# A change to a kernel

A Trainium2 kernel in raw Bass. Each change is traced through the code before it is run; then its result is given, and at the end why.

## The inputs

From the reference program:

~~~python
kernel_name = 'mk_xattn_seq_d4_seqx_r8_858b66'
~~~

The reference program's inputs, by name, type and shape:

~~~text
x: float32 [1, 1024, 128]
ctx_1024: float32 [1, 6404, 128]
mask_1x1xSxS_bk0: bool [1, 1, 1024, 1024]
L0_xattn_attn_norm_w: float32 [128]
L0_xattn_to_qkv_w: float32 [128, 3072]
L0_xattn_to_out_w: float32 [1024, 128]
L0_xattn_persist_mem: float32 [16, 16, 64]
L0_xattn_mem_pool_norm_w: float32 [128]
L0_xattn_to_mem_tokens_w: float32 [128, 128]
L0_xattn_ff_norm_w: float32 [128]
L0_xattn_ff_w1: float32 [128, 682]
L0_xattn_ff_b1: float32 [682]
L0_xattn_ff_w2: float32 [341, 128]
L0_xattn_ff_b2: float32 [128]
L1_xattn_Wq: float32 [128, 128]
L1_xattn_bq: float32 [128]
L1_xattn_Wk: float32 [128, 128]
L1_xattn_bk: float32 [128]
L1_xattn_Wv: float32 [128, 128]
L1_xattn_bv: float32 [128]
L1_xattn_Wo: float32 [128, 128]
L1_xattn_bo: float32 [128]
L1_xattn_W1: float32 [128, 512]
L1_xattn_b1: float32 [512]
L1_xattn_W2: float32 [512, 128]
L1_xattn_b2: float32 [128]
L2_xattn_Wq: float32 [128, 128]
L2_xattn_Wk: float32 [128, 128]
L2_xattn_Wv: float32 [128, 128]
L2_xattn_Wo: float32 [128, 128]
L2_xattn_bo: float32 [128]
L2_xattn_ln_gamma: float32 [128]
L2_xattn_ln_beta: float32 [128]
L3_xattn_sa_wq: float32 [128, 128]
L3_xattn_sa_bq: float32 [128]
L3_xattn_sa_wk: float32 [128, 128]
L3_xattn_sa_bk: float32 [128]
L3_xattn_sa_wv: float32 [128, 128]
L3_xattn_sa_bv: float32 [128]
L3_xattn_sa_wo: float32 [128, 128]
L3_xattn_sa_bo: float32 [128]
L3_xattn_ca_wq: float32 [128, 128]
L3_xattn_ca_bq: float32 [128]
L3_xattn_ca_wk: float32 [128, 128]
L3_xattn_ca_bk: float32 [128]
L3_xattn_ca_wv: float32 [128, 128]
L3_xattn_ca_bv: float32 [128]
L3_xattn_ca_wo: float32 [128, 128]
L3_xattn_ca_bo: float32 [128]
L3_xattn_ff_w1: float32 [128, 512]
L3_xattn_ff_b1: float32 [512]
L3_xattn_ff_w2: float32 [512, 128]
L3_xattn_ff_b2: float32 [128]
L3_xattn_ln1_g: float32 [128]
L3_xattn_ln1_b: float32 [128]
L3_xattn_ln2_g: float32 [128]
L3_xattn_ln2_b: float32 [128]
L3_xattn_ln3_g: float32 [128]
L3_xattn_ln3_b: float32 [128]
~~~

## The kernel

This version passes the check below. Parts that the changes do not touch are left out, as marked.

~~~python
from contextlib import ExitStack
import numpy as np
import concourse.bass as bass
from concourse import mybir
F32 = mybir.dt.float32
BF16 = mybir.dt.bfloat16
U8 = mybir.dt.uint8
ACT = mybir.ActivationFunctionType
ALU = mybir.AluOpType
AX = mybir.AxisListType
P = 128
N = 1024
C = 128
H = 16
HD = C // H
M = 6404
TPI = 4
NPART = 3
NTILE = -(-M // P)
LAST_KEYS = M - (NTILE - 1) * P
CHUNK = 512
NCHUNK = -(-M // CHUNK)
K_RUNS = (3, 2, 1)
NTERM = sum(K_RUNS)
RUN_ROW = [1 + HD * sum(K_RUNS[:p]) for p in range(NPART)]
NR = 1 + NTERM * HD
VC = 3 * HD + 1
QT = N // P
HALF = 512
KRING = 3
KEY_DMAS = 16 * NPART
WV = HD + 1
# ... lines 33 to 44 stand in the diff
SCALE = 1.0 / np.sqrt(np.float32(HD))
DH = 64
SEG = 64
NEX = 32
WK = NEX + P
DFF = 341
FFT = [(0, 128), (128, 128), (256, 85)]
FF = 512
RMS_EPS = 1.1920929e-07
LN_EPS = 1e-05
# ... lines 55 to 63 left out
class Core:
    def __init__(self, nc, ctx):
        self.nc = nc
        self.ctx = ctx
        self.count = 0
# ... lines 69 to 75 left out
    def name(self, text):
        self.count += 1
        return f"{text}_{self.count}"
def scope_tools(k, ctx):
    nc = k.nc
    def sb(text, shape, dt=F32):
        return ctx.enter_context(nc.sbuf_tensor(k.name(text), shape, dt))
    def ps(text, shape):
        return ctx.enter_context(nc.psum_tensor(k.name(text), shape, F32))
    def sem(text):
        k.phase_sems.append(ctx.enter_context(nc.semaphore(k.name(text))))
        return k.phase_sems[-1]
# ... lines 88 to 98 left out
def linear(k, pieces, evacuate, on="vector", beside=None, beside_vector=None):
    nc = k.nc
    with ExitStack() as ctx:
        sb, ps, sem = scope_tools(k, ctx)
# ... lines 103 to 108 left out
        def _(pe):
            for n, (rows, cols, pairs) in enumerate(pieces):
                if n >= 4:
                    pe.wait_ge(bank_free, base + n - 3)
                for i, (w, a) in enumerate(pairs):
                    mm = pe.matmul(banks[n % 4][0:rows, 0:cols], w, a, start=(i == 0), stop=(i == len(pairs) - 1))
                mm.then_inc(product_ready, 1)
        def take(eng):
            for n, (rows, cols, _) in enumerate(pieces):
                eng.wait_ge(product_ready, base + n + 1)
                evacuate(eng, n, banks[n % 4][0:rows, 0:cols]).then_inc(bank_free, 1)
# ... lines 120 to 138 left out
        _, _, sem = scope_tools(k, ctx)
# ... lines 140 to 160 left out
def rms_norm(k, x, w, out, squares, root, n=N):
    nc = k.nc
    width = min(n, HALF)
    parts = range(n // width)
    with ExitStack() as ctx:
        _, ps, sem = scope_tools(k, ctx)
        bank = [ps("mean", [P, HALF]) for _ in parts]
# ... lines 168 to 179 left out
        def _(act):
            for c in parts:
                act.activation(cols(squares, c, width), cols(x, c, width), ACT.Square).then_inc(squared, 1)
# ... lines 183 to 187 left out
        def _(dve):
            for c in parts:
                dve.wait_ge(root_ready, c + 1)
                dve.reciprocal(cols(root, c, width), cols(root, c, width)).then_inc(inverted, 1)
# ... lines 192 to 194 left out
def layer_norm(k, x, g, b, out, centred, root, beside=None):
    nc = k.nc
    with ExitStack() as ctx:
        sb, ps, sem = scope_tools(k, ctx)
        bank = [ps("mean", [P, HALF]) for _ in range(2)]
# ... lines 200 to 214 left out
        def _(pe):
            for c in range(2):
                pe.matmul(bank[c][:], k.mean_w[:], cols(x, c), start=True, stop=True).then_inc(mean_ready, 1)
# ... lines 218 to 233 left out
        def _(dve):
            for c in range(2):
                dve.wait_ge(mean_ready, c + 1)
                dve.tensor_tensor(cols(centred, c), cols(x, c), bank[c][:], ALU.subtract).then_inc(centred_ready, 1)
# ... lines 238 to 243 left out
def load_everything(k, d):
    nc = k.nc
    sb, _, _ = scope_tools(k, k.ctx)
# ... lines 247 to 252 left out
    k.ident_b = sb("ident_b", [P, P], BF16)
# ... lines 254 to 257 left out
    with ExitStack() as ctx:
        _, _, sem = scope_tools(k, ctx)
# ... lines 260 to 269 left out
        def _(dve):
# ... lines 271 to 274 left out
            dve.tensor_copy(k.ident_b[:], k.ident[:]).then_inc(constant, 1)
# ... lines 276 to 293 left out
    sb, _, _ = scope_tools(k, k.ctx)
# ... lines 295 to 298 left out
        sb, _, _ = scope_tools(k, lctx)
# ... lines 300 to 310 left out
        sb, _, _ = scope_tools(k, lctx)
# ... lines 312 to 355 left out
        sb, ps, sem = scope_tools(k, ctx)
# ... lines 357 to 391 left out
def windowed_attention(k, qp, kp, v_tok, v_ext, mask):
    nc = k.nc
    with ExitStack() as ctx:
        sb, ps, sem = scope_tools(k, ctx)
# ... lines 396 to 400 left out
        pr = sb("probs", [P, QT, WK])
        pn = sb("probs_normed", [P, 2, QT, WK])
        nmax = sb("neg_max", [P, 2, QT])
# ... lines 404 to 407 left out
        scores_ready = sem("scores_ready")
        masked_ready = sem("masked_ready")
        max_ready = sem("max_ready")
        exp_ready = sem("exp_ready")
# ... lines 412 to 419 left out
        def _(pe):
            def scores(h):
# ... lines 422 to 424 left out
                for t in range(QT):
                    q = qp[r, h // 2, P * t:P * (t + 1)]
                    mm = pe.matmul(score[:, t, 0:WK], q, kp[r, h // 2, t, :], start=True, stop=True)
                mm.then_inc(scores_ready, 1)
            def turn(h, c):
# ... lines 430 to 433 left out
                for t in range(4):
                    pe.transpose(pt_tok[:, P * t:P * (t + 1)], pn[:, h % 2, 4 * c + t, NEX:WK], k.ident[:])
                    mm = pe.transpose(pt_ext[0:NEX, P * t:P * (t + 1)], pn[:, h % 2, 4 * c + t, 0:NEX], k.ident[:])
                mm.then_inc(turned, 1)
            def values(h, c):
                rows = slice(DH * (h % 2), DH * (h % 2 + 1))
# ... lines 440 to 514 left out
        sb, _, _ = scope_tools(k, lctx)
# ... lines 516 to 543 left out
        sb, ps, sem = scope_tools(k, ctx)
        bank = [ps("q_product", [P, HALF]) for _ in range(2)]
# ... lines 546 to 590 left out
def key_value_terms(k, src, tk, ni, wk, bk, wv, bv_row, k_parts, vb, qb, q_parts,
# ... lines 592 to 594 left out
    with ExitStack() as ctx:
        sb, ps, sem = scope_tools(k, ctx)
# ... lines 597 to 647 left out
        def _(pe):
            for c in range(ni):
# ... lines 650 to 654 left out
                for t in range(TPI):
                    o = cw * c + tk * t
                    mm = pe.matmul(vps[c % 2][0:tk, C * t:C * (t + 1)], src[:, o:o + tk], wv, start=True, stop=True)
# ... lines 658 to 725 left out
def clear_self_rows(k, kb, qb):
    with ExitStack() as ctx:
        _, _, sem = scope_tools(k, ctx)
        cleared = sem("cleared")
# ... lines 730 to 735 left out
def self_attention(k, tk, ni, kb, qb, vb, k_parts, o_raw, mask):
# ... lines 737 to 739 left out
    with ExitStack() as ctx:
        sb, ps, sem = scope_tools(k, ctx)
        sc_bank = [ps("scores", [P, HALF]) for _ in range(2)]
        mx_bank = [ps("max_scores", [P, 2, HALF]) for _ in range(2)]
        acc = ps("values_sum", [P, HALF])
        small = ps("small", [P, HALF])
        pr = sb("probs", [P, 2 * TPI, HALF])
        pr_low = sb("probs_low", [P, 2 * TPI, HALF], BF16)
        mx = sb("chunk_max", [P, 2 * ni * QT])
        nmax = sb("neg_max", [P, QT], BF16)
        keys_loaded = sem("keys_loaded")
        scores_ready = sem("scores_ready")
        exp_ready = sem("exp_ready")
        low_pool = sem("low_pool")
        low_dve = sem("low_dve")
        tile_used = sem("tile_used")
        max_scores = sem("max_scores")
        max_taken = sem("max_taken")
        head_max = sem("head_max")
# ... lines 759 to 784 left out
        def _(sp):
            def load(h, at):
                for p, run_length in enumerate(K_RUNS):
                    rows = RUN_ROW[p]
                    sp.dma_start(kb[rows:rows + HD * run_length, bass.ds(at, nk)],
                                 k_parts[bass.ds(h, 1), 0:run_length].rearrange("o p d n -> (o p d) n"))\
                      .then_inc(keys_loaded, 16)
            for h in range(KRING):
                load(h, h * nk)
                sp.wait_ge(keys_loaded, KEY_DMAS * (h + 1))
            with sp.Fori(KRING, H) as h:
                at = sp.snap((h % KRING) * nk)
                scored = sp.snap((h - KRING + 1) * (2 * TPI * ni))
                sp.wait_ge(scores_ready, scored)
                load(h, at)
            sp.wait_ge(keys_loaded, KEY_DMAS * H)
        @block.tensor
        def _(pe):
            def max_chunk(h, i, n0, units):
                kof = pe.snap((h % KRING) * nk + i * cw)
                qof = pe.snap(h * N)
                for u in units:
                    n = n0 + u
                    if not (isinstance(n, int) and n < 2):
                        pe.wait_ge(max_taken, n - 1)
                    for v in range(2):
                        t = 2 * u + v
                        out = mx_bank[u % 2][:, v, 0:cw]
                        mm = pe.matmul(out, qb[:, bass.ds(qof + t * P, P)], kb[:, bass.ds(kof, cw)],
                                       start=True, stop=False)
                        mm = pe.matmul(out, k.ident_b[:], mask[0][:, bass.ds(i * cw + t * nk, cw)],
                                       start=False, stop=True)
                    mm.then_inc(max_scores, 1)
            def values(tile, slot, first_tile=False, last_tile=False):
# ... lines 819 to 822 left out
                for t in range(QT):
                    half = 2 * slot + t // 4
# ... lines 825 to 828 left out
                    mm = pe.matmul(out, pr_low[0:tk, half, a:a + P], v, start=False, stop=last_tile,
                                   skip_group_check=True)
                mm.then_inc(tile_used, 1)
            def turn_max(h, part):
                pe.wait_ge(head_max, h + 1)
                if not (isinstance(h, int) and h == 0 and part == 0):
                    pe.wait_ge(max_in_q, 2 * h + part)
                for t in range(4):
                    mm = pe.matmul(small[0:1, P * t:P * (t + 1)], nmax[:, 4 * part + t:4 * part + t + 1], k.ident_b[:],
                                   start=True, stop=True)
                mm.then_inc(max_turned, 1)
            def body(h, i, first, last, ahead):
# ... lines 841 to 845 left out
                for j in range(TPI):
                    for c in range(2):
                        n = 2 * TPI * g + 2 * j + c
                        if not (isinstance(n, int) and n < 2):
                            pe.wait_ge(exp_ready, n - 1)
                        mm = pe.matmul(sc_bank[c][0:tk, :], kb[:, bass.ds(kof + j * tk, tk)],
                                       qb[:, bass.ds(qof + c * HALF, HALF)], start=True, stop=False)
                        mm = pe.matmul(sc_bank[c][0:tk, :], k.ident_b[:],
                                       mask[1][:, bass.ds((i * TPI + j) * N + c * HALF, HALF)],
                                       start=False, stop=True)
                        mm.then_inc(scores_ready, 1)
                    if ahead and not (last and ends(h)):
                        if last:
                            if j == 0:
                                pe.wait_ge(keys_loaded, KEY_DMAS * (h + 3))
# ... lines 861 to 871 left out
            pe.wait_ge(keys_loaded, KEY_DMAS)
# ... lines 873 to 875 left out
            pe.wait_ge(keys_loaded, KEY_DMAS * 2)
# ... lines 877 to 883 left out
        def _(act):
# ... lines 885 to 888 left out
            def body(h, i, first, last, ahead):
                g = h * ni + i
                g = g if isinstance(g, int) else act.snap(g)
                for j in range(TPI):
                    tile = TPI * g + j
                    for c in range(2):
                        act.wait_ge(scores_ready, 2 * TPI * g + 2 * j + c + 1)
                        if c == 0 and not (isinstance(tile, int) and tile < TPI):
                            act.wait_ge(tile_used, tile - TPI + 1)
                        act.activation(pr[0:tk, 2 * j + c, :], sc_bank[c][0:tk, :], ACT.Exp).then_inc(exp_ready, 1)
# ... lines 899 to 904 left out
        def _(pool):
            def body(h, i, first, last, ahead):
# ... lines 907 to 909 left out
                for j in range(TPI):
                    pool.wait_ge(exp_ready, 2 * TPI * g + 2 * j + 1)
# ... lines 912 to 915 left out
        def _(dve):
            def take_max(n, slot, i, u):
                dve.wait_ge(max_scores, n + 1)
                dve.tensor_reduce(mx[:, bass.ds(slot * (ni * QT) + i * QT + 2 * u, 2)], mx_bank[u % 2][:, :, 0:cw],
                                  AX.X, ALU.max).then_inc(max_taken, 1)
            def head_maximum(h, taken):
                dve.wait_ge(max_taken, taken)
                if not (isinstance(h, int) and h == 0):
                    dve.wait_ge(max_turned, 2 * h)
                slot = h % 2 if isinstance(h, int) else dve.snap(h % 2)
                dve.tensor_reduce(nmax[:], mx[:, bass.ds(slot * (ni * QT), ni * QT)].rearrange("p (i t) -> p t i", t=QT),
                                  AX.X, ALU.max, negate=True).then_inc(head_max, 1)
            def take_acc(h):
                dve.wait_ge(tile_used, (h + 1) * (TPI * ni))
                copy = dve.tensor_copy(o_raw[:, bass.ds(h * (QT * VC), QT * VC)], acc[:, 0:QT * VC])
                copy.then_inc(acc_taken, 1)
            def low_part(tiles_before, slot, of_last_head=False):
                dve.wait_ge(exp_ready, 2 * tiles_before + 2)
                if of_last_head:
                    half, a = 2 * slot, HALF // 2
                    dve.tensor_tensor(pr_low[0:tk, half, a:HALF], pr[0:tk, half, a:HALF], high(half, a, HALF),
                                      ALU.subtract)
                half = 2 * slot + 1
                dve.tensor_tensor(pr_low[0:tk, half, 0:HALF], pr[0:tk, half, 0:HALF], high(half, 0, HALF),
                                  ALU.subtract).then_inc(low_dve, 1)
            def body(h, i, first, last, ahead):
# ... lines 942 to 945 left out
                for j in range(TPI):
# ... lines 947 to 950 left out
                    if ahead and not (last and ends(h)):
                        hm, im = (h + 2, 0) if last else (h + 1, i + 1)
                        slot = hm % 2 if isinstance(hm, int) else dve.snap(hm % 2)
# ... lines 954 to 963 left out
def normalised_output(k, o_raw, out_t, any_key):
    nc = k.nc
    with ExitStack() as lctx:
        sb, _, _ = scope_tools(k, lctx)
# ... lines 968 to 972 left out
        seen = any_key[:].unsqueeze(1).to_broadcast([P, H, QT])
# ... lines 974 to 981 left out
        with ExitStack() as ctx:
            _, ps, sem = scope_tools(k, ctx)
            bank = [ps("turned", [P, HALF]) for _ in range(2)]
            turned = sem("turned")
            copied = sem("copied")
# ... lines 987 to 993 left out
            def _(act):
                for c in range(2):
                    act.wait_ge(turned, 4 * (c + 1))
                    act.activation(cols(out_t, c), bank[c][:], ACT.Copy).then_inc(copied, 1)
def head_rows(half):
    return slice(64 * half, 64 * half + KROWS)
def score_rows(half):
    return slice(64 * half, 64 * half + KROWS + 1)
def key_terms(k, wk, bk, kb, qb, q_parts, k_parts):
    nc = k.nc
    with ExitStack() as ctx:
        sb, ps, sem = scope_tools(k, ctx)
        bank = [ps("k_product", [P, CHUNK]) for _ in range(3)]
# ... lines 1007 to 1017 left out
        def width(c):
            return min(CHUNK, M - CHUNK * c)
        @block.gpsimd
        def _(pool):
            for half in range(2):
                pool.memset(kb[64 * half + 32:64 * half + 64, :].bitcast(F32), PAIR_OF_ONES).then_inc(ones, 1)
            pool.wait_ge(ones, 2)
        @block.tensor
        def _(pe):
            for c in range(NCHUNK):
                if c >= 3:
                    pe.wait_ge(rest_ready, c - 2)
                pe.matmul(bank[c % 3][:, 0:width(c)], wk, k.ctx_t[:, CHUNK * c:CHUNK * c + width(c)],
                          start=True, stop=True).then_inc(product, 1)
        @block.scalar
        def _(act):
            def middle_part(c):
                act.wait_ge(rest_ready, c + 1)
                act.activation(part[:, 1, c % 3, 0:width(c)], rest[:, c % 3, 0:width(c)], ACT.Copy).then_inc(middle, 1)
            for c in range(NCHUNK):
                act.wait_ge(product, c + 1)
                if c >= 3:
                    act.wait_ge(stored[c % 3], 16 * NPART * (c // 3))
                src = bank[c % 3][:, 0:width(c)]
                if bk is None:
                    act.activation(part[:, 0, c % 3, 0:width(c)], src, ACT.Copy).then_inc(high, 1)
                else:
                    act.activation(part[:, 0, c % 3, 0:width(c)], src, ACT.Identity, bias=bk).then_inc(high, 1)
                if c >= 1:
                    middle_part(c - 1)
            middle_part(NCHUNK - 1)
        @block.vector
        def _(dve):
            def low_part(c):
                dve.wait_ge(middle, c + 1)
                dve.tensor_tensor(part[:, 2, c % 3, 0:width(c)], rest[:, c % 3, 0:width(c)],
                                  part[:, 1, c % 3, 0:width(c)], ALU.subtract).then_inc(low, 1)
            for c in range(NCHUNK):
# ... lines 1056 to 1058 left out
                src, first = bank[c % 3][:, 0:width(c)], part[:, 0, c % 3, 0:width(c)]
                if bk is None:
                    dve.tensor_tensor(rest[:, c % 3, 0:width(c)], src, first, ALU.subtract).then_inc(rest_ready, 1)
                else:
                    dve.scalar_tensor_tensor(out=rest[:, c % 3, 0:width(c)], in0=src, scalar=bk, in1=first,
# ... lines 1064 to 1066 left out
            low_part(NCHUNK - 1)
        @block.sync
        def _(sp):
            for half in range(2):
                for p in range(NPART):
                    for r in range(K_RUNS[p]):
                        row = 64 * half + FIRST_ROW[p] + HD * r
                        sp.dma_start(qb[row:row + HD, 0:H * HALF].rearrange("r (h n) -> r h n", h=H),
                                     q_parts[:, p, :, HALF * half:HALF * (half + 1)].rearrange("h d n -> d h n"))\
                          .then_inc(fetched, 16)
            for c in range(NCHUNK):
                sp.wait_ge(high, c + 1)
                sp.wait_ge(middle, c + 1)
                sp.wait_ge(low, c + 1)
                for p in range(NPART):
                    sp.dma_start(k_parts[:, p, :, CHUNK * c:CHUNK * c + width(c)], part[:, p, c % 3, 0:width(c)])\
                      .then_inc(stored[c % 3], 16)
# ... lines 1084 to 1111 stand in the diff
        sb, ps, sem = scope_tools(k, ctx)
        sc = ps("scores", [P, 3, HALF])
        mxb = ps("max_scores", [P, 2, 2, CHUNK])
        acc = ps("values_sum", [P, HALF])
# ... lines 1116 to 1121 stand in the diff
        v_ones = sem("v_ones")
        keys_loaded = [sem("keys_loaded") for _ in range(KRING)]
# ... lines 1124 to 1138 stand in the diff
        @block.sync
        def _(sp):
            def load_keys(h):
                for half in range(2):
                    for p, run_length in enumerate(K_RUNS):
                        row = 64 * half + FIRST_ROW[p]
                        sp.dma_start(keys(slice(row, row + HD * run_length), h, 0, M),
# ... lines 1146 to 1159 stand in the diff
            load_keys(0)
            load_keys(1)
            max_rows(0)
# ... lines 1163 to 1169 stand in the diff
                if h + 1 < H:
                    max_rows(h + 1)
            store_values(H - 1)
            for b in range(2):
# ... lines 1174 to 1191 stand in the diff
                if c < NCHUNK - 1:
                    for t in range(4):
                        o = CHUNK * c + P * t
                        mm = pe.matmul(sc[:, c % 3, P * t:P * (t + 1)], k.ctx_t[:, o:o + P], wv, start=True, stop=True)
                else:
                    o = CHUNK * c
                    for t in range(2):
                        pe.matmul(sc[:, c % 3, P * t:P * (t + 1)], k.ctx_t[:, o + P * t:o + P * (t + 1)], wv,
                                  start=True, stop=True)
                    for half in range(2):
# ... lines 1202 to 1254 stand in the diff
                values(i)
        @block.scalar
        def _(act):
            def place(dst_rows, t0, count, src):
                return act.activation(vb[dst_rows, :, t0:t0 + count, 0:HD].rearrange("p h t d -> p t h d"),
                                      src.rearrange("p (t h d) -> p t h d", t=count, h=H), ACT.Copy)
            for c in range(NCHUNK - 1):
                act.wait_ge(v_product, c + 1)
                place(slice(0, P), 4 * c, 4, sc[:, c % 3, :]).then_inc(v_copied, 1)
            c = NCHUNK - 1
            act.wait_ge(v_product, NCHUNK)
            place(slice(0, P), 4 * c, 2, sc[:, c % 3, 0:2 * P])
# ... lines 1267 to 1296 stand in the diff
                dve.wait_ge(tile_used, NTILE * (h + 1))
                if h >= 2:
# ... lines 1299 to 1314 stand in the diff
        sb, _, sem = scope_tools(k, ctx)
        sums = sb("sums", [P, N])
        totals = sb("totals", [P, N])
        fetched = [sem("fetched") for _ in range(4)]
        inverted = sem("inverted")
        scaled = sem("scaled")
        block = open_phase(k, ctx)
        @block.sync
        def _(sp):
            for b in range(4):
                sp.dma_start(cols(totals, b, QBLOCK),
                             o_whole[:, 32 * b + HD:32 * b + WV, :].to_broadcast([H, HD, QBLOCK])).then_inc(fetched[b], 16)
                sp.dma_start(cols(sums, b, QBLOCK), o_whole[:, 32 * b:32 * b + HD, :]).then_inc(fetched[b], 16)
        @block.vector
        def _(dve):
# ... lines 1330 to 1332 left out
            for b in range(4):
# ... lines 1334 to 1336 left out
                if bv is not None:
# ... lines 1338 to 1340 left out
    sb, _, _ = scope_tools(k, ctx)
# ... lines 1342 to 1348 left out
        sb, _, _ = scope_tools(k, lctx)
# ... lines 1350 to 1356 left out
        linear(k, [(P, HALF, [(w2[:, g, :], hid[:, g, HALF * c:HALF * (c + 1)]) for g in range(FF // P)])
                   for c in range(2)],
               lambda e, n, b: e.scalar_tensor_tensor(out=cols(k.x, n), in0=b, scalar=b2, in1=cols(k.x, n),
                                                      op0=ALU.add, op1=ALU.add))
def project_residual(k, o_t, w, b):
    linear(k, halves(P, w, o_t), lambda e, n, bank: e.scalar_tensor_tensor(
        out=cols(k.x, n), in0=bank, scalar=b, in1=cols(k.x, n), op0=ALU.add, op1=ALU.add))
def program(nc, d, out):
    with ExitStack() as ctx:
        k = Core(nc, ctx)
# ... lines 1367 to 1373 stand in the diff
        sb, _, _ = scope_tools(k, ctx)
        kb = k.key_ring
        qb = k.queries
        hn = sb("normed", [P, N])
        o_t = hn
        def attend(prefix, src, w, bq, bk, bv, then=lambda: None):
            with ExitStack() as c2:
# ... lines 1381 to 1387 stand in the diff
        with ExitStack() as c2:
            weights = []
            attend("L1_xattn_", k.x, ("Wq", "Wk", "Wv"), v["L1_xattn_bq"], v["L1_xattn_bk"], v["L1_xattn_bv"],
                   then=lambda: weights.append(load_ffn(k, c2, "ff1", d["ff_w1_1"], d["ff_b1_1"], d["ff_w2_1"])))
            project_residual(k, o_t, k.w["L1_xattn_Wo"], v["L1_xattn_bo"])
            ffn(k, k.x, weights[0], v["L1_xattn_b2"], gelu=True)
        attend("L2_xattn_", k.x, ("Wq", "Wk", "Wv"), None, None, None)
        project_residual(k, o_t, k.w["L2_xattn_Wo"], v["L2_xattn_bo"])
        with ExitStack() as c2:
# ... lines 1397 to 1416 left out
            vb = s2("values", [P, H, QT, VC], BF16)
            o_raw = s2("o_raw", [P, H * QT * VC])
            clear_self_rows(k, kb, qb)
            query_terms(k, hn, k.w["L3_xattn_sa_wq"], v["L3_xattn_sa_bq"], q_parts)
            key_value_terms(k, hn, P, 2, k.w["L3_xattn_sa_wk"], v["L3_xattn_sa_bk"], k.w["L3_xattn_sa_wv"],
                            d["bv_sa"], k_self, vb, qb, q_parts,
                            beside_vector=lambda dve: dve.tensor_reduce(any_key[:], bytes_qk[:], AX.X, ALU.max))
            self_attention(k, P, 2, kb, qb, vb, k_self, o_raw, (m_qk, m_kq))
# ... lines 1425 to 1430 left out
        with ExitStack() as c2:
            weights = []
            attend("L3_xattn_", hn, ("ca_wq", "ca_wk", "ca_wv"), v["L3_xattn_ca_bq"], v["L3_xattn_ca_bk"], v["L3_xattn_ca_bv"],
                   then=lambda: weights.append(load_ffn(k, c2, "ff3", d["ff_w1_3"], d["ff_b1_3"], d["ff_w2_3"])))
# ... lines 1435 to 1501 left out
~~~

## The check

Each version is built for the chip and then run in the instruction-level simulator with its race detector on. The run must end, and the outputs must be finite and agree with the reference within bounds. A version can fail by a data race, a semaphore race, a deadlock, NaN or inf, wrong values, a read of memory that it has not written, or a refusal by the build. The simulator fills memory that was never written with NaN and refuses most reads of bytes that still belong to an earlier tile.

## Change 1, to the kernel above

~~~diff
--- before.py
+++ after.py
@@ -33,12 +33,22 @@
 KROWS = NTERM * HD
 FIRST_ROW = [HD * sum(K_RUNS[:p]) for p in range(NPART)]
 HEAD_SLOTS = 2 * (NTILE - 1) + 1
-HEAD_UNITS = 4 * NCHUNK
-NOPS = 2 * (H * HEAD_SLOTS // 3) + (1 if H * HEAD_SLOTS % 3 else 0)
+HELP_CHUNKS = 8
+HELPS = 2 * HELP_CHUNKS
+HELP_AT = [4, 11, 18, 25, 32]
+EXP_TRIPLES = -(-HEAD_SLOTS // 3)
+TRIPLES = EXP_TRIPLES + len(HELP_AT)
+FIRST_OPS = 2 * len(HELP_AT) + 2
+NOPS = 2 * TRIPLES * (H - 1) - 1 + 2 * EXP_TRIPLES - 1
+HEAD_UNITS = 4 * NCHUNK - HELP_CHUNKS
+TURN_AFTER = 2
+NENTRY = H * (HEAD_UNITS + 1)
 RING = 15
 HOLD = 6
-LEAD = 12
+LEAD = 6
 QBLOCK = 256
+HELP_FOLDS = HELP_CHUNKS - 1 + 2
+HEAD_MAX_AT = 34
 LAG = 2
 BIG = 1.0e30
 PAIR_OF_ONES = float(np.uint32(0x3F803F80).view(np.float32))
@@ -1084,28 +1094,71 @@
             for b in range(3):
                 sp.wait_ge(stored[b], 16 * NPART * len(range(b, NCHUNK, 3)))
             sp.wait_ge(fetched, 16 * 2 * NTERM)
-def slots_through(op):
-    return 3 * ((op + 1) // 2) + (2 if op % 2 == 0 else 0)
-def op_of_slot(g):
-    return 2 * (g // 3) + (1 if g % 3 == 2 else 0)
-def slots_of_op(op):
-    return range(slots_through(op) - (2 if op % 2 == 0 else 1), slots_through(op))
-def tiles_in(slots):
-    return NTILE * (slots // HEAD_SLOTS) + (slots % HEAD_SLOTS) // 2
-def units_through(op):
-    return min(H * HEAD_UNITS, HEAD_UNITS + LEAD + -(-HEAD_UNITS * slots_through(op - op % 2) // HEAD_SLOTS))
+def op_number(h, triple, odd):
+    return 2 * TRIPLES * h + 2 * triple + odd - (1 if h == H - 1 else 0)
+def op_place(n):
+    h = min(n // (2 * TRIPLES), H - 1)
+    if n >= op_number(H - 1, 0, 0):
+        h = H - 1
+    at = n - op_number(h, 0, 0)
+    return h, at // 2, at % 2
+def triple_of_exp(h, e):
+    if h == H - 1:
+        return e
+    return e + sum(1 for at in HELP_AT if at <= e + HELP_AT.index(at))
+def exps_before(h, triple):
+    if h == H - 1:
+        return triple
+    return triple - sum(1 for at in HELP_AT if at < triple)
+def op_of_slot(h, x):
+    return op_number(h, triple_of_exp(h, x // 3), 1 if x % 3 == 2 else 0)
+def exp_slots(h, triple, odd):
+    if h < H - 1 and triple in HELP_AT:
+        return range(0)
+    x = 3 * exps_before(h, triple)
+    return range(x + 2, min(x + 3, HEAD_SLOTS)) if odd else range(x, x + 2)
+def helps_of(h, triple, odd):
+    if h < H - 1 and triple in HELP_AT:
+        i = 1 + 3 * HELP_AT.index(triple)
+        return h + 1, (range(i + 2, i + 3) if odd else range(i, i + 2))
+    if h < H - 2 and triple == TRIPLES - 1 and odd:
+        return h + 2, range(0, 1)
+    return None
+def first_help(p):
+    if p == 0:
+        return 0, range(0, 1)
+    if p == FIRST_OPS - 1:
+        return 1, range(0, 1)
+    i = 1 + 3 * ((p - 1) // 2)
+    return 0, (range(i, i + 2) if p % 2 == 1 else range(i + 2, i + 3))
+def entries_through(n):
+    last = NENTRY if n > op_number(H - 2, HEAD_MAX_AT, 1) else NENTRY - 1
+    return min(last, HEAD_UNITS + LEAD + -(-(HEAD_UNITS + 1) * (n + 1) // (2 * TRIPLES)))
+def max_entry(w):
+    if w < HEAD_UNITS:
+        return 0, w
+    h, v = (w - HEAD_UNITS) // (HEAD_UNITS + 1) + 1, (w - HEAD_UNITS) % (HEAD_UNITS + 1)
+    if h == H or v == TURN_AFTER:
+        return h - 1, None
+    return h, (v if v < TURN_AFTER else v - 1)
+def unit_of(v):
+    tiles = QT // 2 - 1
+    if v < tiles * HELP_CHUNKS:
+        return v // tiles, 1 + v % tiles
+    v -= tiles * HELP_CHUNKS
+    return HELP_CHUNKS + v // 4, v % 4
 def tiles_through():
     done, total = [], 0
-    for op in range(NOPS):
-        if op % 2 == 1 and op >= 3:
-            slots = slots_through(op - 2)
-            ready = tiles_in(slots)
-            if slots % HEAD_SLOTS < HOLD:
-                ready = min(ready, NTILE * (slots // HEAD_SLOTS))
+    for n in range(NOPS):
+        if n >= 3 and op_place(n)[2] == 1:
+            h, triple, odd = op_place(n - 2)
+            slots = exp_slots(h, triple, odd)
+            x = slots[-1] + 1 if slots else 3 * exps_before(h, triple)
+            ready = NTILE * h + (NTILE if x >= HEAD_SLOTS else x // 2 if x >= HOLD else 0)
             total = max(total, min(ready, total + 2))
         done.append(total)
     return done
-def cross_attention(k, kb, qb, vb, k_parts, nm, o_whole, wv):
+def cross_attention(k, kb, qb, vb, k_parts, o_whole, wv):
     nc = k.nc
     tiles_by = tiles_through()
     with ExitStack() as ctx:
@@ -1116,6 +1169,8 @@
         pr = sb("probs", [P, RING, HALF])
         mx = sb("chunk_max", [P, 2, NCHUNK, 2, QT // 2])
         nmax = sb("neg_max", [P, QT], BF16)
+        nrow = sb("neg_max_rows", [QT, P], BF16)
+        hb = sb("helped_scores", [P, HELPS, CHUNK], BF16)
         acc_s = sb("values_sum_s", [P, 2, QBLOCK])
         v_product = sem("v_product")
         v_copied = sem("v_copied")
@@ -1124,15 +1179,24 @@
         max_scores = sem("max_scores")
         max_taken = sem("max_taken")
         head_max = sem("head_max")
-        max_stored = sem("max_stored")
         rows_loaded = sem("rows_loaded")
         scores_ready = sem("scores_ready")
-        exp_ready = sem("exp_ready")
+        act_done = sem("act_done")
+        folded = sem("folded")
+        helped = sem("helped")
+        cleared = sem("cleared")
         tile_used = sem("tile_used")
         acc_zeroed = sem("acc_zeroed")
         acc_taken = sem("acc_taken")
         o_stored = [sem("o_stored") for _ in range(2)]
         block = open_phase(k, ctx)
+        def helps_copied(h, i):
+            if h == 0:
+                return 1 + (0 if i == 0 else 2 * ((i - 1) // 3) + (2 if i % 3 == 0 else 1))
+            triple, odd = HELP_AT[(i - 1) // 3], (1 if i % 3 == 0 else 0)
+            return FIRST_OPS + op_number(h - 1, triple, odd) + 1
+        def turn_entry(h):
+            return NENTRY - 1 if h == H - 1 else HEAD_UNITS + h * (HEAD_UNITS + 1) + TURN_AFTER
         def keys(half, h, lo, hi):
             at = (h % KRING) * M
             return kb[half, at + lo:at + hi]
@@ -1146,14 +1210,11 @@
                                      k_parts[h, 0:run_length].rearrange("p d n -> (p d) n"))\
                           .then_inc(keys_loaded[h % KRING], 16)
             def max_rows(h):
-                sp.wait_ge(head_max, h + 1)
-                sp.dma_start(nm[h].rearrange("t p -> p t"), nmax[:],
-                             allow_slow_non_contiguous=True).then_inc(max_stored, 16)
-                sp.wait_ge(max_stored, 16 * (h + 1))
+                sp.wait_ge(max_taken, turn_entry(h) + 1)
                 for half in range(2):
                     row = 64 * half + KROWS
                     sp.dma_start(qb[row:row + 1, HALF * h:HALF * (h + 1)].rearrange("o (j p) -> o j p", p=P),
-                                 nm[h:h + 1, 4 * half:4 * (half + 1)]).then_inc(rows_loaded, 16)
+                                 nrow[4 * half:4 * (half + 1), :]).then_inc(rows_loaded, 16)
             def store_values(h):
                 sp.wait_ge(acc_taken, h + 1)
                 sp.dma_start(o_whole[h], acc_s[:, h % 2, :]).then_inc(o_stored[h % 2], 16)
@@ -1163,7 +1224,7 @@
             for h in range(H):
                 if h + 2 < H:
                     if h >= 1:
-                        sp.wait_ge(scores_ready, op_of_slot(HEAD_SLOTS * h - 1) + 1)
+                        sp.wait_ge(scores_ready, FIRST_OPS + op_of_slot(h - 1, HEAD_SLOTS - 1) + 1)
                     load_keys(h + 2)
                 if h >= 1:
                     store_values(h - 1)
@@ -1174,18 +1235,35 @@
                 sp.wait_ge(o_stored[b], 16 * (H // 2))
         @block.tensor
         def _(pe):
-            def max_unit(u):
-                h, c, j = u // HEAD_UNITS, u % HEAD_UNITS // 4, u % 4
+            seen = []
+            def need_keys(h):
+                if h not in seen:
+                    seen.append(h)
+                    pe.wait_ge(keys_loaded[h % KRING], 16 * 2 * NPART * (h // KRING + 1))
+            def max_matmul(out, h, c, j, half):
                 w = min(CHUNK, M - CHUNK * c)
-                if u % HEAD_UNITS == 0:
-                    pe.wait_ge(keys_loaded[h % KRING], 16 * 2 * NPART * (h // KRING + 1))
-                if u >= 2:
-                    pe.wait_ge(max_taken, u - 1)
-                for half in range(2):
-                    rows = head_rows(half)
-                    mm = pe.matmul(mxb[:, u % 2, half, 0:w], qb[rows, HALF * h + P * j:HALF * h + P * (j + 1)],
-                                   keys(rows, h, CHUNK * c, CHUNK * c + w), start=True, stop=True)
-                mm.then_inc(max_scores, 1)
+                rows = head_rows(half)
+                return pe.matmul(out[:, 0:w], qb[rows, HALF * h + P * j:HALF * h + P * (j + 1)],
+                                 keys(rows, h, CHUNK * c, CHUNK * c + w), start=True, stop=True)
+            def max_entries(lo, hi):
+                for w in range(lo, hi):
+                    h, v = max_entry(w)
+                    if w >= 2:
+                        pe.wait_ge(max_taken, w - 1)
+                    if v is None:
+                        pe.wait_ge(head_max, h + 1)
+                        mm = pe.matmul(mxb[0:QT, w % 2, 0, 0:P], nmax[:], k.ident_b[:], start=True, stop=True)
+                    else:
+                        need_keys(h)
+                        c, j = unit_of(v)
+                        for half in range(2):
+                            mm = max_matmul(mxb[:, w % 2, half, :], h, c, j, half)
+                    mm.then_inc(max_scores, 1)
+            def help_op(at, h, halves_of_units):
+                need_keys(h)
+                for b, i in enumerate(halves_of_units):
+                    mm = max_matmul(sc[:, at + b, :], h, i // 2, 0, i % 2)
+                mm.then_inc(scores_ready, 1)
             def value_projection(c):
                 if c >= 3:
                     pe.wait_ge(v_copied, c - 2)
@@ -1202,53 +1280,61 @@
                         mm = pe.matmul(sc[32 * half:32 * half + LAST_KEYS, c % 3, 2 * P:3 * P], k.ctx_t[:, M - LAST_KEYS:M],
                                        wv, start=True, stop=True)
                 mm.then_inc(v_product, 1)
-            def score_slot(g):
-                h, x = g // HEAD_SLOTS, g % HEAD_SLOTS
+            def score_slot(h, x, bank):
                 q = slice(HALF * h, HALF * (h + 1))
                 if x < 2 * (NTILE - 1):
                     rows, t = score_rows(x % 2), x // 2
-                    return pe.matmul(sc[:, g % 3, :], keys(rows, h, P * t, P * (t + 1)), qb[rows, q],
+                    return pe.matmul(sc[:, bank, :], keys(rows, h, P * t, P * (t + 1)), qb[rows, q],
                                      start=True, stop=True)
                 for half in range(2):
                     rows = score_rows(half)
-                    mm = pe.matmul(sc[32 * half:32 * half + LAST_KEYS, g % 3, :], keys(rows, h, M - LAST_KEYS, M),
+                    mm = pe.matmul(sc[32 * half:32 * half + LAST_KEYS, bank, :], keys(rows, h, M - LAST_KEYS, M),
                                    qb[rows, q], start=True, stop=True)
                 return mm
-            def score_op(n):
-                if n >= 2:
-                    pe.wait_ge(exp_ready, n - 1)
-                for g in slots_of_op(n):
-                    if g % HEAD_SLOTS == 0:
-                        pe.wait_ge(rows_loaded, 32 * (g // HEAD_SLOTS + 1))
-                    mm = score_slot(g)
+            def ring_op(n):
+                h, triple, odd = op_place(n)
+                pe.wait_ge(act_done, FIRST_OPS + (n if (h, triple, odd) == (H - 1, 0, 0) else n - 1))
+                help_job = helps_of(h, triple, odd)
+                if help_job is not None:
+                    help_op(2 * odd, *help_job)
+                    return
+                for b, x in enumerate(exp_slots(h, triple, odd)):
+                    if x == 0:
+                        pe.wait_ge(rows_loaded, 32 * (h + 1))
+                    mm = score_slot(h, x, 2 * odd + b)
                 mm.then_inc(scores_ready, 1)
             def values(i):
                 h, t = i // NTILE, i % NTILE
                 tail = t == NTILE - 1
-                g = HEAD_SLOTS * h + 2 * t
-                pe.wait_ge(exp_ready, op_of_slot(g if tail else g + 1) + 1)
+                x = 2 * t
+                pe.wait_ge(act_done, FIRST_OPS + op_of_slot(h, x if tail else x + 1) + 1)
                 if t == 0 and h >= 1:
                     pe.wait_ge(acc_taken, h)
                 for b in range(4):
                     rows = slice(32 * (b // 2), 32 * (b // 2) + LAST_KEYS) if tail else slice(0, P)
-                    slot = (g if tail else g + b // 2) % RING
+                    slot = (3 * EXP_TRIPLES * h + (x if tail else x + b // 2)) % RING
                     mm = pe.matmul(acc[32 * b:32 * b + WV, 0:QBLOCK], vb[rows, h, t, :],
                                    pr[rows, slot, QBLOCK * (b % 2):QBLOCK * (b % 2 + 1)],
                                    start=(t == 0), stop=tail, skip_group_check=True)
                 mm.then_inc(tile_used, 1)
             pe.wait_ge(acc_zeroed, 1)
-            for c in range(3):
-                value_projection(c)
-            for u in range(HEAD_UNITS + LEAD):
-                max_unit(u)
-                if u % 4 == 3 and u // 4 + 3 < NCHUNK:
-                    value_projection(u // 4 + 3)
-            pe.wait_ge(v_copied, NCHUNK + 1)
+            for w in range(HEAD_UNITS + LEAD):
+                max_entries(w, w + 1)
+                if w < 2 * NCHUNK:
+                    if w % 2 == 1:
+                        value_projection(w // 2)
+                    continue
+                p = w - 2 * NCHUNK
+                if p == 0:
+                    pe.wait_ge(v_copied, NCHUNK + 1)
+                if p < FIRST_OPS:
+                    if p >= 2:
+                        pe.wait_ge(act_done, p if p == FIRST_OPS - 1 else p - 1)
+                    help_op(0 if p % 2 == 1 and p < FIRST_OPS - 1 else 2, *first_help(p))
             pe.wait_ge(v_ones, 1)
             for n in range(NOPS):
-                score_op(n)
-                for u in range(units_through(n - 1) if n else HEAD_UNITS + LEAD, units_through(n)):
-                    max_unit(u)
+                ring_op(n)
+                max_entries(entries_through(n - 1) if n else HEAD_UNITS + LEAD, entries_through(n))
                 for i in range(tiles_by[n - 1] if n else 0, tiles_by[n]):
                     values(i)
             for i in range(tiles_by[NOPS - 1], H * NTILE):
@@ -1267,30 +1353,66 @@
             for half in range(2):
                 rows = slice(32 * half, 32 * half + LAST_KEYS)
                 place(rows, NTILE - 1, 1, sc[rows, c % 3, 2 * P:3 * P]).then_inc(v_copied, 1)
+            def copy_help(at, h, halves_of_units):
+                a, b = halves_of_units[0], halves_of_units[-1] + 1
+                if a == 0 and h >= 1:
+                    act.wait_ge(folded, h)
+                act.activation(hb[:, a:b, :], sc[:, at:at + b - a, :], ACT.Copy).then_inc(act_done, 1)
+            for p in range(FIRST_OPS):
+                act.wait_ge(scores_ready, p + 1)
+                copy_help(0 if p % 2 == 1 and p < FIRST_OPS - 1 else 2, *first_help(p))
             for n in range(NOPS):
-                slots = slots_of_op(n)
-                act.wait_ge(scores_ready, n + 1)
-                if slots[-1] >= RING:
-                    freed = slots[-1] - RING
-                    act.wait_ge(tile_used, NTILE * (freed // HEAD_SLOTS) + freed % HEAD_SLOTS // 2 + 1)
-                a, b = slots[0], slots[-1] + 1
-                act.activation(pr[:, a % RING:a % RING + b - a, :], sc[:, a % 3:a % 3 + b - a, :], ACT.Exp)\
-                   .then_inc(exp_ready, 1)
+                h, triple, odd = op_place(n)
+                act.wait_ge(scores_ready, FIRST_OPS + n + 1)
+                help_job = helps_of(h, triple, odd)
+                if help_job is not None:
+                    copy_help(2 * odd, *help_job)
+                    continue
+                slots = exp_slots(h, triple, odd)
+                g, count = 3 * EXP_TRIPLES * h + slots[0], len(slots)
+                freed = g + count - 1 - RING
+                if freed >= 0:
+                    act.wait_ge(tile_used, NTILE * (freed // (3 * EXP_TRIPLES))
+                                + min(freed % (3 * EXP_TRIPLES) // 2, NTILE - 1) + 1)
+                act.activation(pr[:, g % RING:g % RING + count, :], sc[:, 2 * odd:2 * odd + count, :], ACT.Exp)\
+                   .then_inc(act_done, 1)
         @block.gpsimd
         def _(pool):
             pool.memset(vb[:, :, :, HD:WV], 1.0).then_inc(v_ones, 1)
         @block.vector
         def _(dve):
-            def take_max(u):
-                h, c, j = u // HEAD_UNITS, u % HEAD_UNITS // 4, u % 4
-                w = min(CHUNK, M - CHUNK * c)
-                dve.wait_ge(max_scores, u + 1)
-                dve.tensor_reduce(mx[:, h % 2, c, :, j], mxb[:, u % 2, :, 0:w], AX.X, ALU.max)\
-                   .then_inc(max_taken, 1)
-            def head_maximum(h):
-                dve.wait_ge(max_taken, HEAD_UNITS * (h + 1))
-                if h >= 1:
-                    dve.wait_ge(max_stored, 16 * h)
+            def take_entry(w):
+                h, v = max_entry(w)
+                dve.wait_ge(max_scores, w + 1)
+                if v is None:
+                    if h >= 1:
+                        dve.wait_ge(rows_loaded, 32 * h)
+                    dve.tensor_copy(nrow[:], mxb[0:QT, w % 2, 0, 0:P]).then_inc(max_taken, 1)
+                else:
+                    c, j = unit_of(v)
+                    width = min(CHUNK, M - CHUNK * c)
+                    dve.tensor_reduce(mx[:, h % 2, c, :, j], mxb[:, w % 2, :, 0:width], AX.X, ALU.max)\
+                       .then_inc(max_taken, 1)
+            def fold(h, t):
+                first, last = 3 * t + 1, 3 * t + 4
+                done = HELP_FOLDS * h
+                for unit in range(max(1, first // 2), last // 2):
+                    copied = helps_copied(h, 2 * unit + 1)
+                    dve.wait_ge(act_done, copied)
+                    if unit > 1:
+                        dve.wait_ge(helped, done + unit - 1)
+                    dve.tensor_tensor(hb[:, 0:2, :], hb[:, 0:2, :], hb[:, 2 * unit:2 * unit + 2, :], ALU.max)\
+                       .then_inc(helped, 1)
+                if t == len(HELP_AT) - 1:
+                    for s, width in enumerate((CHUNK // 2, CHUNK // 4)):
+                        dve.wait_ge(helped, done + HELP_CHUNKS - 1 + s)
+                        dve.tensor_tensor(hb[:, 0:2, 0:width], hb[:, 0:2, 0:width], hb[:, 0:2, width:2 * width], ALU.max)\
+                           .then_inc(helped, 1)
+                    dve.wait_ge(helped, done + HELP_FOLDS)
+                    dve.tensor_reduce(mx[:, h % 2, 0, :, 0], hb[:, 0:2, 0:CHUNK // 4], AX.X, ALU.max).then_inc(folded, 1)
+            def head_maximum(h, entries):
+                dve.wait_ge(max_taken, entries)
+                dve.wait_ge(folded, h + 1)
                 dve.tensor_reduce(nmax[:], mx[:, h % 2].rearrange("p c g j -> p (g j) c"), AX.X, ALU.max, negate=True)\
                    .then_inc(head_max, 1)
             def take_values(h):
@@ -1299,16 +1421,31 @@
                     dve.wait_ge(o_stored[h % 2], 16 * (h // 2))
                 dve.tensor_copy(acc_s[:, h % 2, :], acc[:, 0:QBLOCK]).then_inc(acc_taken, 1)
             dve.memset(acc[:], 0.0).then_inc(acc_zeroed, 1)
-            dve.wait_ge(acc_zeroed, 1)
-            u = 0
-            for h in range(H):
-                last = next((n for n in range(NOPS) if tiles_by[n] >= NTILE * (h + 1)), NOPS - 1)
-                while u < units_through(last):
-                    take_max(u)
-                    u += 1
-                    if u % HEAD_UNITS == 0:
-                        head_maximum(u // HEAD_UNITS - 1)
-                take_values(h)
+            dve.memset(mx[:], -3.0e38).then_inc(cleared, 1)
+            dve.wait_ge(cleared, 1)
+            for w in range(HEAD_UNITS + LEAD):
+                take_entry(w)
+                t = (w - 2 * NCHUNK - 4) // 2
+                if w % 2 == 0 and 0 <= t < len(HELP_AT):
+                    fold(0, t)
+                if w == HEAD_UNITS - 1:
+                    head_maximum(0, w + 1)
+            units_done = 1
+            for n in range(NOPS):
+                for w in range(entries_through(n - 1) if n else HEAD_UNITS + LEAD, entries_through(n)):
+                    take_entry(w)
+                    if max_entry(w)[1] == HEAD_UNITS - 1:
+                        ready, units_done = w + 1, units_done + 1
+                h, triple, odd = op_place(n)
+                if h < H - 1 and odd and triple - 2 in HELP_AT:
+                    t = HELP_AT.index(triple - 2)
+                    fold(h + 1, t)
+                if h < H - 1 and odd and triple == HEAD_MAX_AT:
+                    assert units_done == h + 2
+                    head_maximum(h + 1, ready)
+                if n and tiles_by[n] // NTILE > tiles_by[n - 1] // NTILE:
+                    take_values(tiles_by[n - 1] // NTILE)
+            take_values(H - 1)
 def cross_output(k, o_whole, bv, out_t):
     nc = k.nc
     with ExitStack() as ctx:
@@ -1367,7 +1504,6 @@
         q_parts = nc.dram_tensor("q_parts", [H, NPART, HD, N], BF16).ap()
         k_parts = nc.dram_tensor("k_parts", [H, NPART, HD, M], BF16).ap()
         k_self = nc.dram_tensor("k_self", [H, NPART, HD, N], BF16).ap()
-        nm = nc.dram_tensor("neg_max_rows", [H, QT, P], BF16).ap()
         o_whole = nc.dram_tensor("o_whole", [H, P, QBLOCK], F32).ap()
         load_everything(k, d)
         windowed_layer(k, d)
@@ -1381,7 +1517,7 @@
                 vb = scope_tools(k, c2)[0]("values", [P, H, NTILE, WV])
                 query_terms(k, src, k.w[prefix + w[0]], bq, q_parts)
                 key_terms(k, k.w[prefix + w[1]], bk, kb, qb, q_parts, k_parts)
-                cross_attention(k, kb, qb, vb, k_parts, nm, o_whole, k.w[prefix + w[2]])
+                cross_attention(k, kb, qb, vb, k_parts, o_whole, k.w[prefix + w[2]])
             then()
             cross_output(k, o_whole, bv, o_t)
         v = k.v
~~~

### Trace

1. Hunks in order.
 - Constants and schedule functions: HELP_CHUNKS=8, HELPS=16, EXP_TRIPLES=34, TRIPLES=39, FIRST_OPS=12, HEAD_UNITS=44, NENTRY=720, LEAD=6. NTILE=51, NCHUNK=13 and HEAD_SLOTS=101 stand, so NOPS=1169+67=1236.
 - Buffers: adds `nrow` [8,128] and `hb` [128,16,512], both bf16 SBUF.
 - Semaphores: `act_done`, `folded`, `helped`, `cleared`; `max_stored` and `exp_ready` go.
 - sync: row DMAs read `nrow`; key reload waits on shifted `scores_ready`.
 - tensor: max entries, including a turning matmul; help matmuls in the `sc` banks; new bank and ring indices.
 - scalar: `copy_help` into `hb`. vector: `take_entry`, `fold`, `head_maximum`, memset of `mx`.
 - `nm` is dropped from program and call.

2. Op numbering. Head h<15 starts at 78h; head 15 starts at 1169. (14,38,odd) would be n=1169. It has no help and its exp slots are range(101,101), so it is rightly left out. Head 15 ends with triple 33 even at offset 66: 1169+66=1235, the last n. `triple_of_exp(h,4)`=5, `(h,10)`=12 and `(h,33)`=38 invert `exps_before`.

3. `sc` banks. Even ops use banks 0,1 and odd ops bank 2. `ring_op` waits for `FIRST_OPS + n - 1`, so ops through n-2 are evacuated. Do 1168 and 1169, both even, collide? The conditional gives FIRST_OPS+1169 there, which means op 1168 is done. In the prologue p=10 and p=11 both use bank 2, and p=11 waits `act_done` 11. n=1 (bank 2) waits 12. Before p=0 the wait on `v_copied` 14 matches 12+2 increments.

4. Value projection. w=1,3,..,25 gives c=0..12, each once; c>=3 waits `v_copied` c-2. All 13 chunks precede the first help at w=26.

5. Coverage of the maximum. `unit_of` 0..23 gives chunks 0..7 with j=1..3; 24..43 gives chunks 8..12 with j=0..3. Helps i=0..15 are chunk i//2, half i%2, j=0. Folds take units 1 | 2 | 3,4 | 5 | 6,7 for t=0..4: seven, plus two halvings, equals HELP_FOLDS=9. The result lands in `mx[:, h % 2, 0, :, 0]`. Are chunks 1..7 at j=0 unwritten when `head_maximum` reads them? `dve.memset(mx[:], -3.0e38)` fills them, and `cleared` is waited. Rounding helped scores to bf16 only moves a shift that is common to numerator and sum, already held in bf16 `nmax`.

6. `hb` ordering. helps_copied(0,3)=3, (0,5)=4 and (0,15)=11 match copies p=2, 3 and 10. Later heads use the odd op of the right HELP_AT triple. Could half 0 of the next head overwrite a fold still reading? `if a == 0 and h >= 1: act.wait_ge(folded, h)` holds it, and later copies follow on ACT's FIFO queue. Each in-place fold after unit 1 waits on `helped`: unit 2 on done+1, the halvings on done+7 and done+8, the reduce on done+9. The Trainium skill's VectorE page warns that DRAIN does not make a same-engine read-after-write safe; these waits supply what it asks for.

7. Prologue liveness. fold(0,4) runs after w=38 and needs p=10, issued at w=36. ACT's p=11 waits `folded` 1, and only n=1 on PE needs it. head_maximum(0) comes at w=43. The turn entry is w=46, max_entry(46)=(0,None), and PE waits `head_max` 1 there. SP waits `max_taken` 47.

8. Could a turn entry be batched before its `head_maximum`? At n=78h+69, entries_through is 50+45h+ceil(3150/78)=91+45h. The last unit of head h+1 is w=88+45h, inside; its turn is w=91+45h, just outside. So `units_done == h + 2` holds and there is no cycle. For h=14 the cap is 719: unit 718 is inside and turn 719 is outside. At n=1162 the limit is 720, so it is issued. That row is needed at n=1169.

9. `mxb`, `nmax`, `nrow`. Entry w waits `max_taken` w-1, so its bank was taken. The turn computes [128,8]^T by identity, an [8,128] output, all of which is read. The next `head_maximum` follows a wait on the turn's `max_scores`, so PE has read `nmax`. The `nrow` rewrite waits `rows_loaded` 32h, covering both DMAs of every earlier head.

10. Row order is t=4g+j, and `nrow[4 * half:4 * (half + 1), :]` delivers four rows of 128 to the 512-wide destination. Source shape [4,128] meets [1,4,128]. Does that fit? `cols(sums, b, QBLOCK)` against `[H, HD, QBLOCK]` in the passing code is likewise unequal in rank and equal in count. Partition steps stay in dim 0. The builder's treatment of this exact pair is not printed.

11. `pr` ring. Slots are 102h+x, and 102 is a multiple of 3, so no pair wraps mod 15. Values use the same formula. Does ACT wait for tiles PE has not issued? Entering head h+1, tiles of head h stand at 49 after triple 0 and 51 after triple 1; head h+1 then has 2, 4, 6. Exp 0 needs 45, exp 3 odd needs 50, exp 4 needs 51, exp 5 needs 2 of the new head. Into head 15 the total is 48, then 50 (n=1170), 51 (1172), +2 (1174), +4 (1176); the 51 is needed at n=1177. Met.

12. Accumulator. `tiles_by` crosses each of the first 15 boundaries once. At n=1234 ready is 765+48, so head 15 is not complete in the loop and the final `take_values(H - 1)` is the only one. Where one op holds tiles 50 and 51, PE waits `acc_taken`, and DVE has no later PE work before taking.

13. Keys. load_keys(h+2) waits for the last score of head h-1, FIRST_OPS included; max and help reads of that head precede it on PE, whose matmuls complete in program order. First uses of head h+2, entry 89+45h and help (h,38,odd), go through `need_keys`. `seen` skips only repeated waits on one queue.

14. The tail exp reads all partitions of bank 1 while the matmuls write only rows 0..3 and 32..35. Stale rows come from triple 37 (head 15: triple 32), shifted scores and not raw helps, as the last help is at triple 32. They stay finite and unused.

15. Operands: `hb` copies go PSUM to SBUF bf16 on ACT; folds have both inputs starting in quadrant 0; the turn matmul has bf16 on both sides. PSUM stays at 3+4+1=8 banks. SBUF grows by about 16.3 KiB; the full total needs allocations that are left out.

16. No fault has surfaced. The riskiest new access is the turn of `nmax` into `nrow`, closed by the limit 91+45h of step 8 and `dve.wait_ge(rows_loaded, 32 * h)`. What remains is unseen space and the rank-unequal DMA. The forecast is a pass.

Verdict before the run: it passes the check (chance of passing: 88 in 100).

### Result

The version passed the check. It also gave the right result on a Trainium2 chip.

## Why change 1 passed

A near version failed with a data race:

~~~text
PsumBankConflict: PSUM bank conflict (core 0): PE WRITE(scores_165) and the earlier PE WRITE(scores_165) both use PSUM bank 0, partitions 0-31, and nothing orders them: the earlier instruction is PE instruction #6997 and engine PE is only synchronized with PE instructions through #6988. PSUM collision: two Tensor Engine matmuls from different row tiles (stationary operands at SBUF partitions 64 and 0, tiling mode 64x128) write the same PSUM bank quadrant (partitions 0-127 and 0-127) without ordering. The PE array runs different row tiles of one tiling mode concurrently; on trn2 this is NRT error 1004 (PSUM_COLLISION) at 4 or more fp32 columns per matmul and silently wrong sums at 1-2 columns [cut]
~~~

From that version to this one:

~~~diff
--- before.py
+++ after.py
@@ -1294,5 +1294,5 @@
             def ring_op(n):
                 h, triple, odd = op_place(n)
-                pe.wait_ge(act_done, FIRST_OPS + n - 1)
+                pe.wait_ge(act_done, FIRST_OPS + (n if (h, triple, odd) == (H - 1, 0, 0) else n - 1))
                 help_job = helps_of(h, triple, odd)
                 if help_job is not None:
~~~

The easiest place to break was the seam into the last head. `op_number` drops the empty odd op there, so n=1168 (head 14, triple 38, even) and n=1169 (head 15, triple 0, even) are neighbours that both use `sc` banks 0 and 1. The usual wait, `FIRST_OPS + n - 1`, asks for 1180 at n=1169, which covers ops only through n=1167. The conditional asks for `FIRST_OPS + n` = 1181, so the `Exp` of op 1168, and the matmuls it waited for, have finished.

The near version differs in that wait alone. In bank 0, op 1168 writes slot x=99, whose keys start at partition 64, and op 1169 writes slot x=0, at partition 0. The message reports row tiles "64 and 0" in "PSUM bank 0", both on partitions 0-127. It gives instruction numbers but no op numbers; the changed wait takes effect only at n=1169, and op 1168 is the one user of bank 0 that it adds, so this is the pair.

The rule is in the message and in the Trainium skill's PSUM page: two matmuls from different row tiles of one tiling mode may not write one bank and quadrant without ordering. The code also needs the wait so that unread scores are not overwritten. The near version on a chip: not run.

The trace in hindsight. The forecast was right. Step 3 decided it: it asked whether 1168 and 1169 collide and closed on the conditional wait, though without naming the row-tile rule.

False steps. Step 6, "Later heads use the odd op of the right HELP_AT triple": `helps_copied` is called with i = 2 * unit + 1, and it picks the odd op only for i = 3, 9 and 15; for i = 5, 7, 11 and 13 it picks the even op, which is the one that copies those halves, so the waits are still right. Step 12, "Where one op holds tiles 50 and 51": by the code's indices none does. The `HOLD` cap stops at tile 50 of the old head, and tile 51 (the next head's `t == 0`, where `acc_taken` is waited for) starts in a later op. Step 14, "the last help is at triple 32": `helps_of` also gives one at triple 38, odd, for heads 0 to 13; it uses bank 2, so bank 1 is unaffected.

Step 16 ranks the turn of `nmax` as riskiest, above the seam. The pass settles the open doubts of steps 10 and 15: the build accepted the row DMA's shapes and the SBUF total, which rested on left-out allocations.

To carry over. When a schedule drops an op from an alternating bank pattern, recompute the wait at the seam, where "all but the last op" no longer covers the bank's previous user. Check also whether the two matmuls come from different row tiles.
